# A change to a kernel

A Trainium2 kernel in raw Bass. Each change is traced through the code before it is run; then its result is given, and at the end why.

## The inputs

The reference program's inputs, by name, type and shape:

~~~text
x: float32 [50000, 96]
src: int32 [50000]
dst: int32 [50000]
edge_attr_32: float32 [50000, 32]
L0_gnn_W: float32 [96, 96]
L0_gnn_b: float32 [96]
L1_gnn_W1_msg: float32 [96, 96]
L1_gnn_W1_edge: float32 [32, 96]
L1_gnn_W1_root: float32 [96, 96]
L1_gnn_b1: float32 [96]
L1_gnn_W2_msg: float32 [96, 96]
L1_gnn_W2_edge: float32 [32, 96]
L1_gnn_W2_root: float32 [96, 96]
L1_gnn_b2: float32 [96]
L2_gnn_W: float32 [96, 96]
L2_gnn_b: float32 [96]
L3_gnn_W: float32 [96, 96]
L3_gnn_att_src: float32 [96]
L3_gnn_att_dst: float32 [96]
L3_gnn_bias: float32 [96]
~~~

## The kernel

This version passes the check below. Parts that the changes do not touch are left out, as marked.

~~~python
import numpy as np
import concourse.bass as bass
from concourse import mybir
from contextlib import ExitStack
F32 = mybir.dt.float32
I32 = mybir.dt.int32
F16 = mybir.dt.float16
ALU = mybir.AluOpType
ACT = mybir.ActivationFunctionType
D = 96
DE = 32
Q = 8
N_NODES = 50000
N_EDGES = 50000
RAW = 8
LATE = 43
K = 391
KP = K + K % 2
NP = 128 * K
EP = NP
NCH = (K + Q - 1) // Q
FIX = K
TR = EP + 128
YW = D + 2
COUNT, ROW = D, D + 1
BITS = 9
BIG = 1.0e38
FAR = 1 << 20
WHOLE = 1.5 * (1 << 23)
LN_EPS = 1e-5
MSG_EPS = 1e-7
LEAK = 0.01
LEAK_ATT = 0.2
LATE_COL = (NCH - 1) * Q
# ... lines 35 to 37 left out
class Stage(ExitStack):
    def __init__(self, nc):
        super().__init__()
        self.nc, self.sems = nc, []
    def sem(self, name):
        self.sems.append(self.enter_context(self.nc.semaphore(name)))
        return self.sems[-1]
def tiles(c):
    return min(Q, K - c * Q) if c < NCH else 1
def cols(c):
    first = c * Q if c < NCH else FIX
    return slice(first, first + tiles(c))
def rows(table, c):
    if c < NCH:
        return table[0:EP, :].rearrange("(p k) d -> p k d", p=128)[:, cols(c), :]
    return table[EP:TR, :].rearrange("(p k) d -> p k d", k=1)
STARTS = [b * Q for b in range(NCH - 1)] + [NCH * Q - 8, NCH * Q - 4, K, K + 1]
NL = len(STARTS) - 2
def width(c):
    return STARTS[c + 1] - STARTS[c]
def span(c):
    return slice(STARTS[c], STARTS[c + 1])
def part_of(table, c):
    if c < NL:
        return table[0:EP, :].rearrange("(p k) d -> p k d", p=128)[:, span(c), :]
    return table[EP:TR, :].rearrange("(p k) d -> p k d", k=1)
def sums_of(hist, c):
    return hist.rearrange("(p k) d -> p k d", p=128)[:, span(c), :]
def place(G, c):
    slot, first = STARTS[c] // Q % G.shape[1], STARTS[c] % Q
    return G[:, slot, first:first + width(c), :]
def fours(c):
    return sum((width(i) + 3) // 4 for i in range(c))
class Landed:
    def __init__(self, k, name, slots, first=0):
        self.first = first
        self.slots = [k.sem(f"{name}_gathered{s}") for s in range(slots)]
        self.late = [k.sem(f"{name}_late{c}") for c in range(NCH, NL)]
    def of(self, c):
        return self.slots[c % len(self.slots)] if c < NCH else self.late[c - NCH]
    def by(self, c):
        return 16 * ((c - self.first) // len(self.slots) * Q + width(c)) if c < NCH else 16 * width(c)
def entering(step):
    return range(NCH - 1, NL) if step == NCH - 1 else range(step, min(step + 1, NCH - 1))
def due(step, late):
    return [step] if 0 <= step < NL else [NL] if step == NL + late else []
def links(c, q):
    return STARTS[c] + q - c
def kept_before(s, slots):
    return sum(c % slots == s for c in range(NCH - 1))
def select_head(dve, k, F, tile, w):
    dve.tensor_scalar(F[:, 0, 0:w], F[:, 0, 0:w], k.head_early[:, 0:1], None, ALU.mult)
    dve.drain()
    for c in range(NCH - 1, NL):
        for q in range(width(c)):
            at = STARTS[c] + q
            dve.scalar_tensor_tensor(F[:, 0, 0:w], tile(c)[:, q, 0:w], k.dead[:, at:at + 1], F[:, 0, 0:w],
                                     ALU.mult, ALU.add)
            dve.drain()
def make_pick(dve, k):
    for q in range(K - LATE_COL):
        dve.tensor_scalar(k.pick[:, q, :], k.ident[:, :], k.dead[:, LATE_COL + q:LATE_COL + q + 1], None, ALU.mult)
def pick_head(pe, k, out, tile, w, begun):
    for c in range(NCH - 1, NL):
        for q in range(width(c)):
            at = STARTS[c] + q
            last = pe.matmul(out, k.pick[:, at - LATE_COL, :], tile(c)[:, q, 0:w],
                             start=not begun and at == LATE_COL, stop=at == K - 1)
    return last
def rounds(n, s, of):
    return (n - s + of - 1) // of
def clear(sp, sems):
    numbers = sorted(s.num for s in sems)
    firsts = [n for n in numbers if n - 1 not in numbers]
    lasts = [n for n in numbers if n + 1 not in numbers]
    for first, last in zip(firsts, lasts):
        sp.sem_clear(range(first, last + 1))
def turn(pe, psum, tile_of, n, ident):
    for q in range(n):
        last = pe.transpose(psum[0:D, q * 128:(q + 1) * 128], tile_of(q), ident[:, :])
    return last
def split(dve, v, hi, lo, t, ti):
    dve.tensor_scalar(t, v, 0.5, 1.0 / K, ALU.add, ALU.mult)
    dve.drain()
    dve.tensor_copy(ti, t)
    dve.drain()
    dve.tensor_copy(hi, ti)
    dve.drain()
    dve.tensor_tensor(lo, hi, t, ALU.is_gt)
    dve.drain()
    dve.tensor_tensor(hi, hi, lo, ALU.subtract)
    dve.drain()
    return dve.scalar_tensor_tensor(lo, hi, float(-K), v, ALU.mult, ALU.add)
def norm_stats(dve, tile_of, n, st, mv, u, done):
    for q in range(n):
        dve.bn_stats(st[:, q, :], tile_of(q))
    dve.drain()
    for q in range(n):
        last = dve.bn_aggr(mv[:, u, q, :], st[:, q, :])
    last.then_inc(done, 1)
def norm_shift(dve, mv, rstd, shift, u, n, done):
    dve.scalar_tensor_tensor(shift[:, u, 0:n], mv[:, u, 0:n, 0], -1.0, rstd[:, u, 0:n],
                             ALU.mult, ALU.mult).then_inc(done, 1)
def norm_apply(act, tile_of, out_of, rstd, shift, u, n):
    for q in range(n):
        last = act.activation(out_of(q), tile_of(q), ACT.Identity, bias=shift[:, u, q:q + 1],
                              scale=rstd[:, u, q:q + 1])
    return last
def segment_kernel(nc, x, src_k, dst_ext, dst_before, starts, edge_k, W0, b0, W1m, W1e, W1r, b1, W2m, W2e, W2r, b2,
                   Wg, bg, Wa, att, ba, out):
    ctx = ExitStack()
    with ctx:
        def sb(name, shape, dt=F32):
            return ctx.enter_context(nc.sbuf_tensor(name, shape, dt))
        def sem(name):
            return ctx.enter_context(nc.semaphore(name))
        dram = lambda name, shape: nc.dram_tensor(name, shape, F32).ap()
# ... lines 155 to 167 left out
        k.before = shared[:, 0:128]
# ... lines 169 to 173 left out
        k.pid_k = sb("pid_k", [128, 1])
        k.eps = sb("eps", [128, 1])
        k.msg_eps = sb("msg_eps", [128, 1])
        k.src = sb("src", [128, K], I32)
# ... lines 178 to 185 left out
        k.through = sb("through", [D, 128])
# ... lines 187 to 194 left out
        k.O = sb("O", [128, K + 1, D])
# ... lines 196 to 206 left out
def numbering(nc, k, stage, src_k, dst_ext, x, xraw):
    exact = lambda c: 4 if c % 5 == 1 else 3
    ctx = ExitStack()
    with ctx:
        def sb(name, shape, dt=F32):
            return ctx.enter_context(nc.sbuf_tensor("nu_" + name, shape, dt))
        def ps(name):
            return ctx.enter_context(nc.psum_tensor("nu_" + name, [128, 512], F32))
        def sem(name):
            return stage.sem("nu_" + name)
# ... lines 217 to 239 left out
        E = sb("E", [128, K])
        raw = sb("raw", [128, RAW, Q, D])
        psC, psU, psO = ps("psC"), ps("psU"), ps("psO")
        table = nc.dram_tensor("nu_table", (NP + K, 1), F32).ap()
# ... lines 244 to 312 left out
        def _(dve):
            dve.memset(k.eps[:, :], LN_EPS)
            dve.memset(k.msg_eps[:, :], MSG_EPS)
            dve.wait_ge(k.dst_in, 32)
# ... lines 317 to 340 left out
            def amounts():
                dve.memset(g[:, :], 0.0)
                dve.tensor_tensor(fp[:, :], k.pid_k[:, :], offs[:, :], ALU.subtract)
                dve.tensor_tensor(t[:, :], k.next_same[:, :], lasts[:, :], ALU.mult)
                dve.drain()
                dve.tensor_copy(first_free[:, :], fp[:, :]).then_inc(start_known, 1)
                dve.tensor_copy(amount[:, 0, :], t[:, :])
                dve.drain()
            def compress(b):
                step, a, z = 1 << b, amount[:, b % 2, :], amount[:, (b + 1) % 2, :]
                dve.tensor_scalar(moved[:, b, :], a, 31 - b, 31, ALU.logical_shift_left, ALU.arith_shift_right)
                dve.drain()
                dve.scalar_tensor_tensor(z, moved[:, b, :], -1, a, ALU.bitwise_xor, ALU.bitwise_and)
                dve.drain()
                dve.copy_predicated(z[:, 0:K - step], moved[:, b, step:K], a[:, step:K])
                dve.drain()
# ... lines 357 to 392 left out
        def _(act):
            act.wait_ge(consts, 7)
            act.wait_ge(keyed, 1)
            for c in range(NCH):
                if c >= 2:
                    act.wait_ge(tallied, c - 1)
                for q in range(exact(c), tiles(c)):
                    made = act.activation(hot_lo[:, c % 2, q, :], k.iota_lo[:, :], ACT.Sign,
                                          bias=from_lo[:, c * Q + q:c * Q + q + 1])
                made.then_inc(upto_ready, 1)
        @block.tensor
# ... lines 404 to 419 left out
def entry(nc, k, stage, x, dst_before, starts, xs):
    RING = 8
    HOT = 4
    NHOT = (K + HOT - 1) // HOT
    YRING = 4
    HELD_BACK = 36
    TILES = RAW * Q
    GROUPS = TILES // HOT
    LOOKS = 3
    ctx = ExitStack()
    with ctx:
        def sb(name, shape, dt=F32):
            return ctx.enter_context(nc.sbuf_tensor("en_" + name, shape, dt))
        def ps(name, banks=1):
            return ctx.enter_context(nc.psum_tensor("en_" + name, [128, banks * 512], F32))
        def sem(name):
            return stage.sem("en_" + name)
# ... lines 437 to 449 left out
        after = sb("after", [128, 128])
# ... lines 451 to 463 left out
        width = 2 * HOT * KP
# ... lines 465 to 492 left out
        floored = sem("floored")
        rooted = sem("rooted")
        placed_rows = sem("placed_rows")
        x_in = [sem(f"x_in{u}") for u in range(YRING)]
# ... lines 497 to 507 left out
            def load(c):
                u = c % YRING
                if c >= YRING:
                    sp.wait_ge(x_out[u], 16 * (c // YRING))
                sp.dma_start(y[:, u, 0:tiles(c), 0:D], rows(x, c)).then_inc(x_in[u], 16)
# ... lines 513 to 540 left out
        def _(dve):
# ... lines 542 to 608 left out
            def write_table(i, values):
                dve.tensor_copy(ti[:, 0:K], values)
                dve.drain()
                dve.tensor_scalar(low_bits[:, :], ti[:, 0:K], 255, None, ALU.bitwise_and)
                dve.drain()
                dve.tensor_copy(table[:, i, 1, 0:K], low_bits[:, :])
                dve.tensor_tensor(table[:, i, 0, 0:K], values, low_bits[:, :], ALU.subtract).then_inc(tabled, 1)
            def look(n):
                i, tile = n // TILES, n % TILES
                dve.wait_ge(spread, n + 1)
                dve.scalar_tensor_tensor(picked[:, n % LOOKS, 0:K], k.iota_lo[:, 0:K], s_lo[:, tile:tile + 1], psL[n % 2][:, 0:K],
                                         ALU.is_equal, ALU.mult, accum_out=found[:, i, tile:tile + 1])\
                   .then_inc(looked, 1)
            dve.memset(y[:, :, :, COUNT:COUNT + 1], 1.0)
            dve.scalar_tensor_tensor(k.hrow[:, :], k.pid[:, :], float(LATE_COL), dcol[:, :], ALU.mult, ALU.add)
            dve.scalar_tensor_tensor(k.carry_from[:, :], ends[:, 0, :], k.dstf[:, K - 1:K], k.before[:, :],
# ... lines 625 to 642 left out
            write_table(0, s_hi[:, :])
            dve.wait_ge(rooted, 1)
            dve.reciprocal(factor, inv_out[:, :])
            dve.wait_ge(tallied, NHOT + 1)
            dve.reciprocal(t[:, 0:K], psB[:, 0:K])
            dve.drain()
            dve.tensor_tensor(t[:, 0:K], t[:, 0:K], psA[:, 0:K], ALU.mult)
# ... lines 650 to 668 left out
            dve.wait_ge(raw_rooted, 1)
            dve.reciprocal(k.raw_factor[:, :], found[:, 0, :])
            dve.tensor_copy(k.src[:, 0:TILES], found[:, 1, :])
        @block.scalar
        def _(act):
            act.wait_ge(keyed, 1)
            for c in range(NHOT + 1):
                u, n = c % 2, hots(c)
                if c < NHOT:
                    if c >= 2:
                        act.wait_ge(s_tallied, c - 1)
                    for q in range(n):
                        made = act.activation(hot_s_lo[:, u, q, :], k.iota_lo[:, :], ACT.Sign,
                                              bias=s_from[:, c * HOT + q:c * HOT + q + 1])
                    made.then_inc(s_signs, 1)
                act.wait_ge(hot, c + 1)
                act.activation(hot_hi_p[:, u, 0:n, :], hot_hi[:, u, 0:n, :], ACT.Copy,
                               scale=k.pid[:, :] if c < NHOT else 128.0).then_inc(weighted_p, 1)
                if c < GROUPS:
                    act.wait_ge(src_turned, c + 1)
                    act.activation(turned_hi[:, c * HOT * 128:(c + 1) * HOT * 128], psT[:, :], ACT.Copy)\
                       .then_inc(src_copied, 1)
            act.wait_ge(floored, 1)
            act.activation(inv_out[:, :], s_hi[:, :], ACT.Sqrt).then_inc(rooted, 1)
            act.wait_ge(placed_rows, 1)
            for c in range(NCH):
# ... lines 695 to 698 left out
                if c == TILES // LOOKS + 4:
                    act.wait_ge(looked, TILES)
                    act.activation(found[:, 0, :], found[:, 0, :], ACT.Sqrt).then_inc(raw_rooted, 1)
        @block.tensor
        def _(pe):
# ... lines 704 to 720 left out
                                         start=c + q == 0, stop=c * HOT + q == K - 1)
                    done.then_inc(s_tallied, 1)
                pe.wait_ge(weighted_p, c + 1)
                pe.wait_ge(weighted_lo, c + 1)
                for q in range(n):
                    pe.matmul(psA[:, 0:KP], hot_hi_p[:, u, q, :], hot_lo[:, u, q, :], start=first and q == 0, stop=final)
                for q in range(n):
                    done = pe.matmul(psB[:, 0:KP], hot_hi[:, u, q, :], hot_lo[:, u, q, :],
                                     start=first and q == 0, stop=final)
                done.then_inc(tallied, 1)
            pe.wait_ge(src_copied, GROUPS)
            for i in range(2 * TILES):
                if i % TILES == 0:
                    pe.wait_ge(tabled, i // TILES + 1)
                if i >= 2:
                    pe.wait_ge(looked, i - 1)
                tile = i % TILES
                for part in range(2):
                    done = pe.matmul(psL[i % 2][:, 0:KP], turned_hi[:, tile * 128:(tile + 1) * 128],
                                     table[:, i // TILES, part, :], start=part == 0, stop=part == 1)
                done.then_inc(spread, 1)
def layer0(nc, k, stage, old, x, xraw, xs, hist, t1, r1, W0, b0, Wm, Wr, b):
    SLOTS = 4
    HALF = Q // 2
    ctx = ExitStack()
    with ctx:
        def sb(name, shape, dt=F32):
            return ctx.enter_context(nc.sbuf_tensor("l0_" + name, shape, dt))
        def ps(name, banks):
            return ctx.enter_context(nc.psum_tensor("l0_" + name, [128, banks * 512], F32))
        def sem(name):
            return stage.sem("l0_" + name)
        w0 = sb("w0", [D, D])
        b0r = sb("b0r", [128, D])
        no_head = sb("no_head", [128, 1])
        w = sb("w", [D + 1, 2 * D])
        G = sb("G", [128, SLOTS, Q, YW])
        F = sb("F", [128, 1, YW])
        inv = sb("inv", [128, 4, Q])
        st = sb("st", [128, Q, 6])
        mv = sb("mv", [128, 2, Q, 2])
        rstd = sb("rstd", [128, 2, Q])
        shift = sb("shift", [128, 2, Q])
        sT = sb("sT", [D, 2, Q * 128])
        xT = sb("xT", [D + 1, 2, Q * 128])
        tr_out = sb("tr_out", [128, 2, Q, 2 * D])
        psS, psX, psN, psP = ps("psS", 1), ps("psX", 1), ps("psN", 2), ps("psP", 4)
        N = psN[:, :].rearrange("p (q d) -> p q d", q=Q)
        P = psP[:, :].rearrange("p (b d) -> p b d", b=4)
        sums = psN[:, 512:512 + ROW]
        weights = sem("weights")
        gathered = Landed(k, "l0", SLOTS, RAW)
        raw_in = [sem(f"raw_in{s}") for s in range(SLOTS)]
        placed = [k.sem(f"l0_placed{c}") for c in range(LATE, NCH + 1)]
        kept = [sem(f"kept{s}") for s in range(SLOTS)]
        headed = k.sem("l0_headed")
        ready = sem("ready")
        chained = sem("chained")
        linked = sem("linked")
        carried = sem("carried")
        counted = sem("counted")
        turned_s = sem("turned_s")
        copied_s = sem("copied_s")
        mixed = sem("mixed")
        joined = sem("joined")
        measured = sem("measured")
        rooted = sem("rooted")
        factored = sem("factored")
        normed = sem("normed")
        turned_x = sem("turned_x")
        copied_x = sem("copied_x")
        multiplied = sem("multiplied")
        taken = sem("taken")
        stored = [sem(f"stored{u}") for u in range(2)]
        tile = lambda c: place(G, c) if c < NL else F[:, :, :]
        parts = lambda c: [range(a, min(a + HALF, width(c))) for a in range(0, width(c), HALF)]
        LAST = NL + 2
        block = ctx.enter_context(nc.Block())
        @block.sync
        def _(sp):
            clear(sp, old.sems)
            sp.dma_start(w0[:, :], W0).then_inc(weights, 16)
            sp.dma_start(w[0:D, 0:D], Wm).then_inc(weights, 16)
# ... lines 804 to 807 left out
            def load_raw(c):
                s = c % SLOTS
                if c >= SLOTS:
                    sp.wait_ge(turned_s, fours(c - SLOTS + 1))
                    sp.wait_ge(counted, c - SLOTS + 1)
                    sp.wait_ge(chained, c - SLOTS + 2)
                    sp.wait_ge(kept[s], 16 * (c // SLOTS))
                sp.dma_start(tile(c)[:, :, 0:D], raw_rows[:, c, :, :]).then_inc(raw_in[s], 16)
# ... lines 816 to 832 left out
        def _(pool):
# ... lines 834 to 839 left out
            for c in range(RAW, NL):
                s = c % SLOTS
                if SLOTS <= c < NCH:
                    pool.wait_ge(turned_s, fours(c - SLOTS + 1))
                    pool.wait_ge(counted, c - SLOTS + 1)
                    pool.wait_ge(chained, c - SLOTS + 2)
                    pool.wait_ge(kept[s], 16 * (c // SLOTS))
# ... lines 847 to 856 left out
        def _(dve):
            dve.memset(w[D:D + 1, 0:D], 0.0)
            dve.memset(xT[D:D + 1, :, :], 1.0).then_inc(ready, 1)
            make_pick(dve, k)
            dve.wait_ge(weights, 80)
            def chain(c):
                S = tile(c)
                if c < RAW:
                    dve.wait_ge(raw_in[c % SLOTS], 16 * (c // SLOTS + 1))
                    dve.memset(S[:, :, COUNT:YW], 1.0)
                    dve.tensor_tensor(S[:, :, 0:D], S[:, :, 0:D],
                                      k.raw_factor[:, span(c)].unsqueeze(2).to_broadcast([128, Q, D]), ALU.mult)
                else:
                    dve.wait_ge(gathered.of(c), gathered.by(c))
                    dve.tensor_copy(k.src[:, span(c)], S[:, :, ROW])
                dve.drain()
                for q in range(width(c)):
                    at = STARTS[c] + q
                    if at:
                        if q and at > 1:
                            dve.wait_ge(linked, links(c, q - 1))
                        before = S[:, q - 1, 0:ROW] if q else tile(c - 1)[:, width(c - 1) - 1, 0:ROW]
                        done = dve.scalar_tensor_tensor(S[:, q, 0:ROW], before, k.cont[:, at:at + 1],
                                                        S[:, q, 0:ROW], ALU.mult, ALU.add)
                        done.then_inc(linked if q < width(c) - 1 else chained, 1)
            def close():
                dve.wait_ge(headed, 16)
                dve.wait_ge(carried, 1)
                dve.scalar_tensor_tensor(F[:, 0, 0:ROW], F[:, 0, 0:ROW], k.head_early[:, 0:1], sums,
                                         ALU.mult, ALU.add).then_inc(chained, 1)
            def join(c):
                u, n, v = c % 2, width(c), inv[:, c % 4, 0:width(c)]
                block = STARTS[c] // Q if c < NL else NCH
                if c == NL or STARTS[c] % Q == 0:
                    if block < LATE:
                        early = k.early_placed
                        dve.wait_ge(early[block % len(early)], 128 * (block // len(early)) + 16 * tiles(block))
                    else:
                        dve.wait_ge(placed[block - LATE], 16 * tiles(block))
                    for q in range(0, tiles(block), 2):
                        a, n2 = cols(block).start + q, min(2, tiles(block) - q)
                        dve.tensor_tensor(k.O[:, a:a + n2, :], k.O[:, a:a + n2, :],
                                          b0r[:, :].unsqueeze(1).to_broadcast([128, n2, D]), ALU.add)
                dve.wait_ge(counted, c + 1)
                dve.reciprocal(v, v)
                dve.drain()
                if c < NL:
                    dve.tensor_tensor(v, v, k.lastok[:, span(c)], ALU.mult)
                    dve.drain()
                dve.wait_ge(mixed, c + 1)
                for q in range(n):
                    at = STARTS[c] + q
                    last = dve.scalar_tensor_tensor(k.O[:, at, :], N[:, q, 0:D], inv[:, c % 4, q:q + 1],
                                                    k.O[:, at, :], ALU.mult, ALU.add)
                last.then_inc(joined, 1)
                dve.drain()
                norm_stats(dve, lambda q: k.O[:, STARTS[c] + q, :], n, st, mv, u, measured)
            def factors(c):
                u, n = c % 2, width(c)
                dve.wait_ge(rooted, c + 1)
                dve.reciprocal(rstd[:, u, 0:n], rstd[:, u, 0:n])
                dve.drain()
                norm_shift(dve, mv, rstd, shift, u, n, factored)
            for t in range(LAST + 1):
                if t < NCH:
                    chain(t)
                if 1 <= t < NL + 2:
                    join(t - 1)
                    factors(t - 1)
                if t == NCH - 1:
                    for c in range(NCH, NL):
                        chain(c)
                if t == NCH:
                    close()
            dve.tensor_scalar(no_head[:, :], k.has_dead[:, :], -float(FAR), float(FAR), ALU.mult, ALU.add)
            dve.scalar_tensor_tensor(k.nidx[:, 0:K], k.dead[:, :], float(FAR), k.nidx[:, 0:K], ALU.mult, ALU.add)
            dve.drain()
            dve.tensor_tensor(k.nidx[:, FIX:FIX + 1], no_head[:, :], k.nidx[:, FIX:FIX + 1], ALU.add)
        @block.scalar
        def _(act):
            def count(c):
                act.wait_ge(chained, c + 1)
                if c >= 4:
                    act.wait_ge(joined, c - 3)
                act.activation(inv[:, c % 4, 0:width(c)], tile(c)[:, :, COUNT], ACT.Sqrt).then_inc(counted, 1)
            def root(c):
                u, n = c % 2, width(c)
                act.wait_ge(measured, c + 1)
                act.activation(rstd[:, u, 0:n], mv[:, u, 0:n, 1], ACT.Sqrt, bias=k.eps[:, :]).then_inc(rooted, 1)
            def apply(c):
                act.wait_ge(factored, c + 1)
                own = lambda q: k.O[:, STARTS[c] + q, :]
                norm_apply(act, own, own, rstd, shift, c % 2, width(c)).then_inc(normed, 1)
            def copy(c, i, psum, to, turned, multiplied, copied):
                part = parts(c)[i]
                lanes = slice(part[0] * 128, (part[-1] + 1) * 128)
                act.wait_ge(turned, fours(c) + i + 1)
                if c >= 2:
                    act.wait_ge(multiplied, c - 1)
                act.activation(to[0:D, c % 2, lanes], psum[0:D, 0:len(part) * 128], ACT.Copy).then_inc(copied, 1)
            def take(c):
                u = c % 2
                act.wait_ge(multiplied, c + 1)
                if c >= 2:
                    act.wait_ge(stored[u], 32 * (c // 2))
                if width(c) > 1:
                    to = tr_out[:, u, :, :].rearrange("p (b q) d -> p b (q d)", b=4)
                    for a in range(0, (width(c) + 1) // 2, 2):
                        z = min(a + 2, (width(c) + 1) // 2)
                        last = act.activation(to[:, a:z, :], P[:, a:z, 0:4 * D], ACT.Copy)
                    last.then_inc(taken, 1)
                else:
                    act.activation(tr_out[:, u, 0, :], P[:, 0, 0:2 * D], ACT.Copy).then_inc(taken, 1)
            act.wait_ge(ready, 1)
            for t in range(LAST + 1):
                for i in range(2):
                    if t >= 2 and i < len(parts(t - 2)):
                        copy(t - 2, i, psX, xT, turned_x, multiplied, copied_x)
                    if t < NL + 1 and i < len(parts(t)):
                        copy(t, i, psS, sT, turned_s, mixed, copied_s)
                if t < NL + 1:
                    count(t)
                if 1 <= t < NL + 2:
                    root(t - 1)
                    apply(t - 1)
                if t >= 2:
                    take(t - 2)
        @block.tensor
        def _(pe):
            pe.wait_ge(ready, 1)
            pe.wait_ge(weights, 80)
            def turn_half(c, i, psum, tile_of, copied, turned):
                part = parts(c)[i]
                if c + i:
                    pe.wait_ge(copied, fours(c) + i)
                turn(pe, psum, lambda q: tile_of(part[q]), len(part), k.ident).then_inc(turned, 1)
            def turn_s(c, i):
                pe.wait_ge(chained, c + 1)
                turn_half(c, i, psS, lambda q: tile(c)[:, q, 0:D], copied_s, turned_s)
            def turn_x(c, i):
                pe.wait_ge(normed, c + 1)
                turn_half(c, i, psX, lambda q: k.O[:, STARTS[c] + q, :], copied_x, turned_x)
            def mix(c):
                pe.wait_ge(copied_s, fours(c + 1))
                if c >= 1:
                    pe.wait_ge(joined, c)
                for q in range(width(c)):
                    last = pe.matmul(N[:, q, 0:D], sT[:, c % 2, q * 128:(q + 1) * 128], w0[:, :], start=True, stop=True)
                last.then_inc(mixed, 1)
            def multiply(c):
                pe.wait_ge(copied_x, fours(c + 1))
                if c >= 1:
                    pe.wait_ge(taken, c)
                for q in range(width(c)):
                    last = pe.matmul(P[:, q // 2, q % 2 * 2 * D:(q % 2 + 1) * 2 * D],
                                     xT[:, c % 2, q * 128:(q + 1) * 128], w[:, :], start=True, stop=True)
                last.then_inc(multiplied, 1)
# ... lines 1014 to 1028 left out
def layer1(nc, k, stage, old, name, table, root_rows, hist, edge_k, We, to, node):
    first = name == "a"
    SLOTS = 4
    HELD = 3
    PACK = Q // 2
    ctx = ExitStack()
    with ctx:
        def sb(tag, shape, dt=F32):
            return ctx.enter_context(nc.sbuf_tensor(f"l1{name}_{tag}", shape, dt))
        def ps(tag, banks):
            return ctx.enter_context(nc.psum_tensor(f"l1{name}_{tag}", [128, banks * 512], F32))
        def sem(tag):
            return stage.sem(f"l1{name}_{tag}")
        we = sb("we", [PACK * DE, PACK * D])
        G = sb("G", [128, SLOTS, Q, D])
        F = sb("F", [128, 1, D])
        R = sb("R", [128, HELD, Q, D])
# ... lines 1046 to 1048 left out
        if first:
# ... lines 1050 to 1054 left out
            P = psP[:, :].rearrange("p (q d) -> p q d", q=Q)
            leaked = psT[:, :].rearrange("p (q d) -> p q d", q=Q)[:, :, 0:D]
        else:
            st = sb("st", [128, Q, 6])
            mv = sb("mv", [128, 2, Q, 2])
            lg = sb("lg", [128, 2, Q])
            rstd = sb("rstd", [128, 2, Q])
            shift = sb("shift", [128, 2, Q])
            m, leaked = (ps(tag, 2)[:, :].rearrange("p (q d) -> p q d", q=Q)[:, :, 0:D] for tag in ("psM", "psL"))
            t_out = sb("t_out", [128, 2, Q, 2 * D])
        WAYS = 1 if first else 2
        psE = [ps(f"psE{u}", 2) for u in range(WAYS)]
        E = [half[:, :].rearrange("p (q d) -> p q d", q=Q) for half in psE]
# ... lines 1068 to 1089 left out
        else:
            measured, rooted, factored, normed = sem("measured"), sem("rooted"), sem("factored"), sem("normed")
            relued, exped, weighted = sem("relued"), sem("exped"), sem("weighted")
        tile = lambda c: place(G, c) if c < NL else F[:, :, :]
        V = lambda c: E[STARTS[c] // Q % WAYS][:, STARTS[c] % Q:STARTS[c] % Q + width(c), 0:D]
        LAST = NL + 1
# ... lines 1096 to 1107 left out
            def load(c):
                for h in range(2) if c < NCH else []:
                    if c >= 1:
                        sp.wait_ge(edged, 2 * (c - 1) + h + 1)
                    sp.dma_start(edge[:, h, :], edge_k[c, h]).then_inc(edge_in[h], 16)
                if c >= HELD:
                    sp.wait_ge(turned if first else joined, c - HELD + 1)
                sp.dma_start(R[:, c % HELD, 0:width(c), :], part_of(root_rows, c)).then_inc(rows_in[c % HELD], 16)
            def store(c):
                u, n = c % 2, width(c)
                if first:
                    sp.wait_ge(taken_t, c + 1)
                    sp.dma_start(part_of(to[0], c), t_out[:, u, 0:n, :]).then_inc(stored[u], 16)
                    sp.wait_ge(taken_r, c + 1)
                    sp.dma_start(part_of(to[1], c), r_out[:, u, 0:n, :]).then_inc(stored[u], 16)
                else:
                    sp.wait_ge(weighted, c + 1)
                    sp.dma_start(part_of(to[0], c), t_out[:, u, 0:n, :]).then_inc(stored[u], 16)
            def keep(h):
                sp.wait_ge(chained, h + 1)
                sp.dma_start(sums_of(hist, h), tile(h)).then_inc(kept[STARTS[h] // Q % SLOTS], 16)
# ... lines 1129 to 1158 left out
        def _(dve):
# ... lines 1160 to 1164 left out
            def chain(c):
                S = tile(c)
# ... lines 1167 to 1201 left out
            def join(c):
# ... lines 1203 to 1220 left out
                else:
# ... lines 1222 to 1224 left out
                    dve.drain()
                    norm_stats(dve, lambda q: k.O[:, STARTS[c] + q, :], n, st, mv, c % 2, measured)
            def factors(c):
                dve.wait_ge(rooted, c + 1)
                norm_shift(dve, mv, rstd, shift, c % 2, width(c), factored)
            def weigh(c):
                u, n = c % 2, width(c)
                dve.wait_ge(exped, c + 1)
                dve.scalar_tensor_tensor(t_out[:, u, 0:n, D:2 * D], m[:, 0:n, :], MSG_EPS, t_out[:, u, 0:n, 0:D],
                                         ALU.add, ALU.mult).then_inc(weighted, 1)
# ... lines 1235 to 1254 left out
        def _(act):
            if not first:
                act.preload_act_table_set("natural_log_exp_and_others")
            act.wait_ge(ready, 1)
            def copy(c):
                act.wait_ge(turned, c + 1)
                if c >= 1:
                    act.wait_ge(multiplied, c)
                act.activation(xT[0:D, 0:width(c) * 128], psT[0:D, 0:width(c) * 128], ACT.Copy).then_inc(copied, 1)
            def take(c):
                u, n = c % 2, width(c)
                act.wait_ge(multiplied, c + 1)
                if c >= 2:
                    act.wait_ge(stored[u], 32 * (c // 2))
                act.activation(t_out[:, u, 0:n, :], P[:, 0:n, 0:D], ACT.Copy).then_inc(taken_t, 1)
                act.activation(r_out[:, u, 0:n, :], P[:, 0:n, D:2 * D], ACT.Copy).then_inc(taken_r, 1)
            def root(c):
                u, n = c % 2, width(c)
                act.wait_ge(measured, c + 1)
                act.activation(lg[:, u, 0:n], mv[:, u, 0:n, 1], ACT.Ln, bias=k.eps[:, :])
                act.drain()
                act.activation(rstd[:, u, 0:n], lg[:, u, 0:n], ACT.Exp, scale=-0.5).then_inc(rooted, 1)
            def apply(c):
                u, n = c % 2, width(c)
                act.wait_ge(factored, c + 1)
                own = lambda q: k.O[:, STARTS[c] + q, :]
                norm_apply(act, own, own, rstd, shift, u, n).then_inc(normed, 1)
                act.drain()
                if c >= 1:
                    act.wait_ge(weighted, c)
                act.activation(m[:, 0:n, :], k.O[:, span(c), :], ACT.Relu).then_inc(relued, 1)
                act.drain()
                if c >= 2:
                    act.wait_ge(stored[u], 16 * (c // 2))
                act.activation(t_out[:, u, 0:n, 0:D], m[:, 0:n, :], ACT.Exp, bias=k.msg_eps[:, :]).then_inc(exped, 1)
            for t in range(LAST + 1):
                if first:
# ... lines 1292 to 1319 left out
            def close():
                pe.wait_ge(chained, NL)
                pe.transpose(psE[0][0:D, 0:128], tile(NL - 1)[:, width(NL - 1) - 1, :], k.ident[:, :]).then_inc(ends_turned, 1)
                pick_head(pe, k, psE[0][:, 512:512 + D], tile, D, False).then_inc(picked, 1)
                pe.wait_ge(ends_chained, 1)
                pe.transpose(psE[0][:, 128:128 + D], chain_out[:, 0:128], k.ident[0:D, 0:D]).then_inc(carried, 1)
            def turn_rows(c):
                pe.wait_ge(joined, c + 1)
                if c >= 1:
                    pe.wait_ge(copied, c)
                turn(pe, psT, lambda q: R[:, c % HELD, q, :], width(c), k.ident).then_inc(turned, 1)
            def multiply(c):
                pe.wait_ge(copied, c + 1)
                if c >= 1:
                    pe.wait_ge(taken_r, c)
                for q in range(width(c)):
                    last = pe.matmul(P[:, q, 0:2 * D], xT[:, q * 128:(q + 1) * 128], w[:, :], start=True, stop=True)
                last.then_inc(multiplied, 1)
# ... lines 1338 to 1347 left out
def layer2(nc, k, stage, old, table, hist, t4, Wg, bg, Wa, att, ba):
    SLOTS = 3
    W2 = 2 * D
    ctx = ExitStack()
    with ctx:
        def sb(name, shape, dt=F32):
            return ctx.enter_context(nc.sbuf_tensor("l2_" + name, shape, dt))
        def ps(name, banks):
            return ctx.enter_context(nc.psum_tensor("l2_" + name, [128, banks * 512], F32))
        def sem(name):
            return stage.sem("l2_" + name)
# ... lines 1359 to 1362 left out
        G = sb("G", [128, SLOTS, Q, W2])
        F = sb("F", [128, 1, W2])
        inv = sb("inv", [128, 2, Q, D])
        vT = sb("vT", [D + 1, Q * 128])
        xT = sb("xT", [D + 1, Q * 128])
        st = sb("st", [128, Q, 6])
        mv = sb("mv", [128, 2, Q, 2])
        lg = sb("lg", [128, 2, Q])
        rstd = sb("rstd", [128, 2, Q])
        shift = sb("shift", [128, 2, Q])
        t_out = sb("t_out", [128, 2, Q, D + 2])
        psT, psX, psN, psP = ps("psT", 2), ps("psX", 2), ps("psN", 2), ps("psP", 2)
        N = psN[:, :].rearrange("p (q d) -> p q d", q=Q)
        W4 = D + 2
        PACK = 5
# ... lines 1378 to 1381 left out
        def parts(n):
            return [(0, min(n, PACK), P0)] + ([(PACK, n, P1)] if n > PACK else [])
# ... lines 1384 to 1399 left out
        measured = sem("measured")
        rooted = sem("rooted")
        factored = sem("factored")
        normed = sem("normed")
# ... lines 1404 to 1410 left out
        LATE = 0
        LAST = NL + LATE + 5
# ... lines 1413 to 1450 left out
        def _(dve):
# ... lines 1452 to 1458 left out
            def chain(c):
                S = tile(c)
# ... lines 1461 to 1471 left out
            def close():
                dve.wait_ge(headed, 16)
                dve.wait_ge(carried, 1)
                dve.scalar_tensor_tensor(F[:, 0, :], F[:, 0, :], k.head_early[:, 0:1], sums,
                                         ALU.mult, ALU.add).then_inc(chained, 1)
            def divide(c):
                v = shares[:, 0:width(c), :]
                dve.wait_ge(inverted, c + 1)
                dve.tensor_tensor(v, v, tile(c)[:, :, D:W2], ALU.mult)
            def join(c):
                u, n = c % 2, width(c)
                dve.drain()
                if c < NL:
                    for q in range(n):
                        at = STARTS[c] + q
                        last = dve.scalar_tensor_tensor(inv[:, u, q, :], shares[:, q, :], k.lastok[:, at:at + 1],
                                                        k.O[:, at, :], ALU.mult, ALU.add)
                else:
                    last = dve.tensor_tensor(inv[:, u, 0:n, :], shares[:, 0:n, :], k.O[:, span(c), :], ALU.add)
                last.then_inc(joined, 1)
            def add(c):
                n = width(c)
                dve.wait_ge(mixed, c + 1)
                dve.tensor_tensor(k.O[:, span(c), :], k.O[:, span(c), :], N[:, 0:n, 0:D], ALU.add).then_inc(added, 1)
            def measure(c):
                u, n = c % 2, width(c)
                dve.drain()
                norm_stats(dve, lambda q: k.O[:, STARTS[c] + q, :], n, st, mv, u, measured)
            def factors(c):
                dve.wait_ge(rooted, c + 1)
                norm_shift(dve, mv, rstd, shift, c % 2, width(c), factored)
            def take_own(c):
                dve.wait_ge(taken, c + 1)
                dve.tensor_copy(k.own[:, span(c), :], t_out[:, c % 2, 0:width(c), D:D + 2]).then_inc(taken_own, 1)
# ... lines 1506 to 1523 left out
        def _(act):
            def invert(c):
                v = shares[:, 0:width(c), :]
                act.wait_ge(chained, c + 1)
                if c >= 1:
                    act.wait_ge(copied_v, c)
                act.activation(v, tile(c)[:, :, 0:D], ACT.Ln)
                act.drain()
                act.activation(v, v, ACT.Exp, scale=-1.0).then_inc(inverted, 1)
            def copy_v(c):
                act.wait_ge(turned_v, c + 1)
                if c >= 1:
                    act.wait_ge(mixed, c)
                act.activation(vT[0:D, 0:width(c) * 128], psT[0:D, 0:width(c) * 128], ACT.Copy).then_inc(copied_v, 1)
            def root(c):
                u, n = c % 2, width(c)
                act.wait_ge(measured, c + 1)
                act.activation(lg[:, u, 0:n], mv[:, u, 0:n, 1], ACT.Ln, bias=k.eps[:, :])
                act.drain()
                act.activation(rstd[:, u, 0:n], lg[:, u, 0:n], ACT.Exp, scale=-0.5).then_inc(rooted, 1)
            def apply(c):
                act.wait_ge(factored, c + 1)
                own = lambda q: k.O[:, STARTS[c] + q, :]
                norm_apply(act, own, own, rstd, shift, c % 2, width(c)).then_inc(normed, 1)
            def copy_x(c):
                act.wait_ge(turned_x, c + 1)
                if c >= 1:
                    act.wait_ge(multiplied, c)
                act.activation(xT[0:D, 0:width(c) * 128], psX[0:D, 0:width(c) * 128], ACT.Copy).then_inc(copied_x, 1)
            def take(c):
                u, n = c % 2, width(c)
                act.wait_ge(multiplied, c + 1)
                if c >= 2:
                    act.wait_ge(stored[u], 16 * (c // 2))
                    act.wait_ge(taken_own, c - 1)
                for a, z, P in parts(n):
                    last = act.activation(t_out[:, u, a:z, :], P[:, 0:z - a, :], ACT.Copy)
                last.then_inc(taken, 1)
            act.preload_act_table_set("natural_log_exp_and_others")
            act.wait_ge(ready, 2)
            for t in range(LAST + 1):
# ... lines 1565 to 1577 left out
        def _(pe):
# ... lines 1579 to 1584 left out
            def turn_v(c):
                pe.wait_ge(joined, c + 1)
                if c >= 1:
                    pe.wait_ge(copied_v, c)
                turn(pe, psT, lambda q: inv[:, c % 2, q, :], width(c), k.ident).then_inc(turned_v, 1)
            def mix(c):
                pe.wait_ge(copied_v, c + 1)
                if c >= 1:
                    pe.wait_ge(added, c)
                for q in range(width(c)):
                    last = pe.matmul(N[:, q, 0:D], vT[:, q * 128:(q + 1) * 128], wg[:, :], start=True, stop=True)
                last.then_inc(mixed, 1)
            def turn_x(c):
                pe.wait_ge(normed, c + 1)
                if c >= 1:
                    pe.wait_ge(copied_x, c)
                turn(pe, psX, lambda q: k.O[:, STARTS[c] + q, :], width(c), k.ident).then_inc(turned_x, 1)
            def multiply(c):
                pe.wait_ge(copied_x, c + 1)
                if c >= 1:
                    pe.wait_ge(taken, c)
                for a, z, P in parts(width(c)):
                    for q in range(a, z):
                        last = pe.matmul(P[:, q - a, :], xT[:, q * 128:(q + 1) * 128], w4[:, :],
                                         start=True, stop=True)
                last.then_inc(multiplied, 1)
# ... lines 1611 to 1623 left out
def layer3(nc, k, stage, t4, hist, out):
    SLOTS = 4
    W3 = D + 1
    SCORE, TOP = D, D + 1
    ctx = ExitStack()
    with ctx:
        def sb(name, shape, dt=F32):
            return ctx.enter_context(nc.sbuf_tensor("l3_" + name, shape, dt))
        def ps(name):
            return ctx.enter_context(nc.psum_tensor("l3_" + name, [128, 512], F32))
        def sem(name):
            return stage.sem("l3_" + name)
        G = sb("G", [128, SLOTS, Q, YW])
        F = sb("F", [128, 1, YW])
        H = sb("H", [128, 2, Q, YW])
# ... lines 1639 to 1652 left out
        X = sb("X", [128, 128])
        XT = sb("XT", [128, 128])
        fixed_top = sb("fixed_top", [128, 4])
        e_out = sb("e_out", [128, 3, Q, D])
        st = sb("st", [128, Q, 6])
        mv = sb("mv", [128, 2, Q, 2])
        rstd = sb("rstd", [128, 2, Q])
        shift = sb("shift", [128, 2, Q])
        psR, psX, psF, psK = ps("psR"), ps("psX"), ps("psF"), ps("psK")
        ex = psK[:, 0:2 * 4 * Q].rearrange("p (u i q) -> p u i q", u=2, i=4)
        share = psK[:, 2 * 4 * Q:2 * 6 * Q].rearrange("p (u i q) -> p u i q", u=2, i=2)
        psY = ctx.enter_context(nc.psum_tensor("l3_psY", [128, 1024], F32))
        psB = ctx.enter_context(nc.psum_tensor("l3_psB", [128, 1024], F32))
# ... lines 1666 to 1688 left out
        measured = sem("measured")
        rooted = sem("rooted")
        factored = sem("factored")
        normed = sem("normed")
        scattered = [k.sem(f"l3_scattered{u}") for u in range(2)]
        tile = lambda c: place(G, c) if c < NL else F[:, :, :]
        LAST = NL + 1
        block = ctx.enter_context(nc.Block())
        @block.sync
        def _(sp):
            for t in range(NL + 2):
                if t < NL + 1:
                    if t >= 2:
                        sp.wait_ge(mixed, t - 1)
                    sp.dma_start(H[:, t % 2, 0:width(t), :], part_of(t4, t)).then_inc(rows_in[t % 2], 16)
                c = t - 1
                if 0 <= c < NCH - 1:
                    sp.wait_ge(chained, c + 1)
                    sp.dma_start(sums_of(hist, c), tile(c)).then_inc(kept[STARTS[c] // Q % SLOTS], 16)
        @block.gpsimd
        def _(pool):
            def gather(c):
                s = c % SLOTS
                if SLOTS <= c < NCH:
                    pool.wait_ge(joined, c - SLOTS + 1)
                    pool.wait_ge(chained, c - SLOTS + 2)
                    pool.wait_ge(kept[s], 16 * (c // SLOTS))
                for q in range(width(c)):
                    at = STARTS[c] + q
                    pool.indirect_dma_start(tile(c)[:, q, :], None, t4,
                                            bass.IndirectOffsetOnAxis(k.src[:, at:at + 1], 0))\
                        .then_inc(gathered.of(c), 16)
            def head():
                for s in range(SLOTS):
                    pool.wait_ge(kept[s], 16 * kept_before(s, SLOTS))
                pool.indirect_dma_start(F[:, 0, :], None, hist, bass.IndirectOffsetOnAxis(k.hrow[:, 0:1], 0))\
                    .then_inc(headed, 16)
            def scatter(c):
                u = c % 2
                pool.wait_ge(normed, c + 1)
                for q in range(width(c)):
                    at = STARTS[c] + q
                    pool.indirect_dma_start(out, bass.IndirectOffsetOnAxis(k.nidx[:, at:at + 1], 0),
                                            k.O[:, at, :], None, bounds_check=NP - 1,
                                            oob_is_err=False).then_inc(scattered[u], 16)
# ... lines 1734 to 1743 left out
        def _(dve):
# ... lines 1745 to 1760 left out
            def score(c):
                u, at, n = c % 2, STARTS[c], width(c)
                S = tile(c)
# ... lines 1764 to 1781 left out
            def compare(c):
                u, n = c % 2, width(c)
                dve.tensor_tensor(mx[:, u, 0:n], dd[:, u, 2, 0:n], own_score[:, span(c)], ALU.max)
                dve.drain()
                dve.tensor_tensor(dd[:, u, 2, 0:n], dd[:, u, 2, 0:n], mx[:, u, 0:n], ALU.subtract)
                dve.tensor_tensor(dd[:, u, 3, 0:n], own_score[:, span(c)], mx[:, u, 0:n], ALU.subtract)\
                   .then_inc(scored, 1)
# ... lines 1789 to 1824 left out
            def close():
                dve.wait_ge(turned, 1)
                dve.tensor_copy(XT[:, :], psX[:, 0:128]).then_inc(copied, 1)
                dve.wait_ge(carried, 1)
                dve.wait_ge(exped, NL + 1)
                dve.scalar_tensor_tensor(F[:, 0, 0:W3], F[:, 0, 0:W3], diag[:, 0:1], psF[:, 0:W3],
                                         ALU.mult, ALU.add).then_inc(chained, 1)
                dve.drain()
            def weigh(c):
# ... lines 1834 to 1839 left out
                dve.drain()
                dve.reciprocal(total[:, 0:n], total[:, 0:n])
                dve.drain()
                dve.tensor_tensor(share[:, u, :, 0:n], ex[:, u, 2:4, 0:n],
                                  total[:, 0:n].unsqueeze(1).to_broadcast([128, 2, n]), ALU.mult)\
                   .then_inc(weighed, 1)
            def join(c):
                u, n = c % 2, width(c)
                shared = lambda i: share[:, u, i, 0:n].unsqueeze(2).to_broadcast([128, n, D])
                mine = e_out[:, c % 3, 0:n, :]
                dve.drain()
                dve.tensor_tensor(neighbours[:, 0:n, :], tile(c)[:, :, 0:D], shared(0), ALU.mult)
                if c >= 3:
                    dve.wait_ge(normed, c - 2)
                dve.wait_ge(rows_in[u], 16 * (c // 2 + 1))
                dve.tensor_tensor(mine, H[:, u, 0:n, 0:D], shared(1), ALU.mult).then_inc(mixed, 1)
                dve.drain()
                dve.tensor_tensor(mine, neighbours[:, 0:n, :], mine, ALU.add).then_inc(joined, 1)
            def measure(c):
                u, n = c % 2, width(c)
                dve.wait_ge(tanhed, c + 1)
                dve.tensor_tensor(e_out[:, c % 3, 0:n, :], tanhs[:, 0:n, :], k.O[:, span(c), :], ALU.add)\
                   .then_inc(summed, 1)
                dve.drain()
                norm_stats(dve, lambda q: e_out[:, c % 3, q, :], n, st, mv, u, measured)
            def factors(c):
                u, n = c % 2, width(c)
                dve.wait_ge(rooted, c + 1)
                dve.reciprocal(rstd[:, u, 0:n], rstd[:, u, 0:n])
                dve.drain()
                norm_shift(dve, mv, rstd, shift, u, n, factored)
            for t in range(LAST + 1):
                if t < NL:
# ... lines 1873 to 1885 left out
        def _(act):
            def exps(c):
                u, n = c % 2, width(c)
                act.wait_ge(scored, c + 1)
                if c >= 2:
                    act.wait_ge(weighed, c - 1)
                act.activation(ex[:, u, :, 0:n], dd[:, u, :, 0:n], ACT.Exp).then_inc(exped, 1)
            def close():
                u = NL % 2
                act.wait_ge(maxed, 1)
                act.activation(X[:, :], X[:, :], ACT.Exp, bias=fixed_top[:, 2:3]).then_inc(weighted, 1)
                act.activation(diag[:, 0:1], fixed_top[:, 3:4], ACT.Exp)
                act.wait_ge(scored, NL + 1)
                act.wait_ge(weighed, NL - 1)
                act.activation(ex[:, u, 2:4, 0:1], dd[:, u, 2:4, 0:1], ACT.Exp).then_inc(exped, 1)
            def tanh(c):
                u, n = c % 2, width(c)
                act.wait_ge(joined, c + 1)
                if c >= 1:
                    act.wait_ge(summed, c)
                act.activation(tanhs[:, 0:n, :], e_out[:, c % 3, 0:n, :], ACT.Tanh).then_inc(tanhed, 1)
            def root(c):
                u, n = c % 2, width(c)
                act.wait_ge(measured, c + 1)
                act.activation(rstd[:, u, 0:n], mv[:, u, 0:n, 1], ACT.Sqrt, bias=k.eps[:, :]).then_inc(rooted, 1)
            def apply(c):
                u, n = c % 2, width(c)
                act.wait_ge(factored, c + 1)
                norm_apply(act, lambda q: e_out[:, c % 3, q, :], lambda q: k.O[:, STARTS[c] + q, :], rstd, shift, u, n)\
                    .then_inc(normed, 1)
            for t in range(LAST + 1):
# ... lines 1917 to 1926 left out
        def _(pe):
            pe.wait_ge(fixed_ready, 1)
            pe.matmul(psR[:, 0:1], k.carry_into[:, :], fixed[:, :], start=True, stop=True).then_inc(started, 1)
            pe.wait_ge(diagonal, 1)
            pe.matmul(psR[:, 128:256], ones[:, :], diag[:, :], start=True, stop=True).then_inc(spread_top, 1)
            pe.wait_ge(weighted, 1)
            pe.transpose(psX[:, 0:128], X[:, :], k.ident[:, :]).then_inc(turned, 1)
            pe.wait_ge(copied, 1)
            pe.wait_ge(chained, NL)
            pe.matmul(psF[:, 0:W3], XT[:, :], tile(NL - 1)[:, width(NL - 1) - 1, 0:W3], start=True, stop=True)\
              .then_inc(carried, 1)
def kernel(**inputs):
# ... lines 1939 to 1942 left out
    def put(name, array):
        arrays[name] = np.ascontiguousarray(array)
        return nc.dram_tensor(name, arrays[name].shape, mybir.dt.from_np(arrays[name].dtype),
                              kind="ExternalInput").ap()
# ... lines 1947 to 1965 left out
    out = nc.dram_tensor("out", (NP, D), F32, kind="ExternalOutput").ap()
# ... lines 1967 to 1970 left out
~~~

## The check

Each version is built for the chip and then run in the instruction-level simulator with its race detector on. The run must end, and the outputs must be finite and agree with the reference within bounds. A version can fail by a data race, a semaphore race, a deadlock, NaN or inf, wrong values, a read of memory that it has not written, or a refusal by the build. The simulator fills memory that was never written with NaN and refuses most reads of bytes that still belong to an earlier tile.

## Change 1, to the kernel above

~~~diff
--- before.py
+++ after.py
@@ -759,6 +759,7 @@
         inv = sb("inv", [128, 4, Q])
         st = sb("st", [128, Q, 6])
         mv = sb("mv", [128, 2, Q, 2])
+        lg = sb("lg", [128, 4, Q])
         rstd = sb("rstd", [128, 2, Q])
         shift = sb("shift", [128, 2, Q])
         sT = sb("sT", [D, 2, Q * 128])
@@ -898,8 +899,6 @@
                         dve.tensor_tensor(k.O[:, a:a + n2, :], k.O[:, a:a + n2, :],
                                           b0r[:, :].unsqueeze(1).to_broadcast([128, n2, D]), ALU.add)
                 dve.wait_ge(counted, c + 1)
-                dve.reciprocal(v, v)
-                dve.drain()
                 if c < NL:
                     dve.tensor_tensor(v, v, k.lastok[:, span(c)], ALU.mult)
                     dve.drain()
@@ -914,8 +913,6 @@
             def factors(c):
                 u, n = c % 2, width(c)
                 dve.wait_ge(rooted, c + 1)
-                dve.reciprocal(rstd[:, u, 0:n], rstd[:, u, 0:n])
-                dve.drain()
                 norm_shift(dve, mv, rstd, shift, u, n, factored)
             for t in range(LAST + 1):
                 if t < NCH:
@@ -938,11 +935,15 @@
                 act.wait_ge(chained, c + 1)
                 if c >= 4:
                     act.wait_ge(joined, c - 3)
-                act.activation(inv[:, c % 4, 0:width(c)], tile(c)[:, :, COUNT], ACT.Sqrt).then_inc(counted, 1)
+                act.activation(lg[:, c % 2, 0:width(c)], tile(c)[:, :, COUNT], ACT.Ln)
+                act.drain()
+                act.activation(inv[:, c % 4, 0:width(c)], lg[:, c % 2, 0:width(c)], ACT.Exp, scale=-0.5).then_inc(counted, 1)
             def root(c):
                 u, n = c % 2, width(c)
                 act.wait_ge(measured, c + 1)
-                act.activation(rstd[:, u, 0:n], mv[:, u, 0:n, 1], ACT.Sqrt, bias=k.eps[:, :]).then_inc(rooted, 1)
+                act.activation(lg[:, 2 + u, 0:n], mv[:, u, 0:n, 1], ACT.Ln, bias=k.eps[:, :])
+                act.drain()
+                act.activation(rstd[:, u, 0:n], lg[:, 2 + u, 0:n], ACT.Exp, scale=-0.5).then_inc(rooted, 1)
             def apply(c):
                 act.wait_ge(factored, c + 1)
                 own = lambda q: k.O[:, STARTS[c] + q, :]
@@ -967,6 +968,7 @@
                     last.then_inc(taken, 1)
                 else:
                     act.activation(tr_out[:, u, 0, :], P[:, 0, 0:2 * D], ACT.Copy).then_inc(taken, 1)
+            act.preload_act_table_set("natural_log_exp_and_others")
             act.wait_ge(ready, 1)
             for t in range(LAST + 1):
                 for i in range(2):
~~~

### Trace

1. The hunks, all in `layer0`.
- Hunk 1 adds the SBUF tensor `lg`, shape [128, 4, Q], fp32.
- Hunk 2 removes `dve.reciprocal(v, v)` and a `dve.drain()` from `join`. It touches `inv`, `counted`.
- Hunk 3 removes the reciprocal of `rstd` and a drain from `factors`. It touches `rstd`, `mv`, `shift`, `rooted`.
- Hunk 4 turns the Sqrt of `count` into Ln to `lg[:, c % 2]`, a drain, and Exp to `inv[:, c % 4]` with `counted`. It turns the Sqrt of `root` into Ln to `lg[:, 2 + u]`, a drain, and Exp to `rstd[:, u]` with `rooted`.
- Hunk 5 adds `act.preload_act_table_set("natural_log_exp_and_others")`.

2. Constants. K = 391, NCH = 49. STARTS holds 0, 8, …, 376 (48 entries), then 384, 388, 391, 392, so it has 52 entries and NL = 50. width(0..47) = 8, width(48) = 4, width(49) = 3, width(50) = 1, LAST = 52.

3. Space and bounds. `lg` costs 4·8·4 = 128 bytes per partition. The full total cannot be formed, since most allocations are left out. Indices are c % 2 in {0, 1} and 2 + u in {2, 3}, all below 4, and the widths are at most 8. The name `l0_lg` clashes with no other name in `layer0`.

4. Who writes `lg` before it is read, and is reuse ordered? Only ScalarE touches it.
- Step t = 0: `count(0)` does Ln to slot 0, drain, Exp from slot 0.
- t = 1: `count(1)` uses slot 1, `root(0)` uses slot 2.
- t = 2: `count(2)` uses slot 0, `root(1)` uses slot 3.
- t = 50: `count(50)` uses slot 0 with width 1, `root(49)` uses slot 3 with width 3.
- t = 51: `root(50)` uses slot 2.
Each Exp reads exactly the columns its Ln wrote, with `act.drain()` between them. The Trainium skill, page "PSUM — Partial Sum Buffer", states that a drain waits for the engine to go fully idle, which closes the read-after-write. Between the Exp of `count(c)` and the Ln of `count(c+2)` stands the drain of `count(c+1)`. Between the Exp of `root(c)` and the Ln of `root(c+2)` stands the drain of `root(c+1)`. The write-after-read is ordered too.

5. `inv` across engines. The Exp now carries `counted`, and `join` waits `counted >= c + 1` before touching `v`. The slot `c % 4` is rewritten after `act.wait_ge(joined, c - 3)`, so `count(4)` waits for `join(0)`. That wait precedes the Ln and therefore the Exp. The SP and Pool waits `counted >= c - SLOTS + 1` protect the read of the COUNT column of `G`. That read is now the Ln, finished by the drain before the Exp increments. Counts per call stay at 1.

6. Hunk 3: did the drain in `factors` order anything besides the reciprocal? `norm_shift` reads `mv[:, u]`, written by `bn_aggr` on VectorE in `join(c)`. The last `bn_aggr` increments `measured`, `root(c)` waits `measured >= c + 1`, and `factors` waits `rooted >= c + 1`. The read follows the write by that chain. `rstd[:, u]` is written by ScalarE and read after `rooted`. Its rewrite in `root(c+2)` comes after `apply(c)` waited on `factored >= c + 1` and after the new drains. `shift[:, u]` is rewritten in `factors(c+2)` after `rooted >= c + 3`, whose Exp follows a drain issued after `apply(c)`. No ordering is lost here.

7. Hunk 2: what did the removed drain in `join` order? Before it stands the bias loop, taken when `c == NL or STARTS[c] % Q == 0`:
`dve.tensor_tensor(k.O[:, a:a + n2, :], k.O[:, a:a + n2, :], b0r…, ALU.add)`, with no `then_inc`.
After it stands
`dve.scalar_tensor_tensor(k.O[:, at, :], N[:, q, 0:D], inv[…], k.O[:, at, :], ALU.mult, ALU.add)`,
which reads and writes the same columns of `k.O` on the same engine. The old drain was unconditional and lay between the two.

8. Trips with c < NL. For c = 0, 25 and 48 the bias adds are followed by `if c < NL:` with the `lastok` multiply and `dve.drain()`. That drain separates the adds from the reads of `k.O`, and the multiply from the pointer read of `inv`. For c = 49, STARTS = 388 and 388 % 8 = 4, so there is no bias add. Columns 388..390 were biased in `join(48)` (block 48, tiles = min(8, 391 − 384) = 7), several drains earlier. These trips are ordered.

9. The last trip, c = NL = 50, reached at t = 51 since `1 <= t < NL + 2`. Here block = NCH = 49, tiles(49) = 1, cols(49).start = FIX = 391, so a = 391 and n2 = 1. STARTS[50] = 391. The VectorE stream is now:
- wait `placed[49 - 43]` ≥ 16
- add `b0r` into `k.O[:, 391:392, :]`
- wait `counted` ≥ 51
- the `c < NL` branch is skipped, and its drain with it
- wait `mixed` ≥ 51
- `scalar_tensor_tensor` reads and writes `k.O[:, 391, :]`.
The two datapath instructions are neighbours, on the same 96 floats.

10. Can either wait order them? The add increments nothing, so a chain would need a later VectorE increment before the read, and there is none between them. `counted` = 51 comes from `count(50)`, which waits `chained >= 51`. The final `chained` increment on VectorE is that of `close()` at t = NCH = 49, two steps before `join(50)`. `mixed` = 51 comes from `mix(50)`, which waits `copied_s` and `joined >= 50`, given by `join(49)`. Both waits rest on work older than the add. The order of the TensorE loop is left out, but it cannot tie `mix(50)` to an instruction that signals nothing. The Trainium skill, page "VectorE: DVE Perf Modes", warns that the per-op pipeline flush does not make a same-engine read-after-write safe, and that a consecutive op without a semaphore read stale tail data on trn2. The pair is an unordered read-after-write on SBUF.

11. Values. exp(−0.5·ln x) equals 1/sqrt(x), so `inv` and `rstd` keep their meaning. A count of 0 would give ln 0 = −inf and then +inf, and the old 1/sqrt(0) was +inf as well, so no new non-finite case arises in `inv`. The variance plus 1e-5 is positive. The Trainium skill, page "ScalarE: Activation LUTs", gives exp an error of at most a few hundred ULP, a relative error near 1e-5, and puts exp and ln in this one set with copy and identity in every set.

12. Hunk 5 and legality. All new operands are fp32 SBUF with an immediate scale and a [128, 1] bias, which ACTIVATE accepts. The preload adds no wait and touches no tensor. No wait threshold changed and no increment was added or removed, so no deadlock or semaphore race is introduced.

13. Weighing. `lg`, `inv`, `rstd` and `shift` are ordered, the values are equivalent, and the build should accept 128 more bytes. One fault remains and is present on every schedule: in `join(50)` the bias add to `k.O[:, 391, :]` and the following `scalar_tensor_tensor` on the same bytes have lost their only drain. The forecast is a data race reported on that VectorE pair, near the end of `layer0`.

Verdict before the run: it fails with a data race (chance of passing: 10 in 100).

### Result

The version failed with a data race.

~~~text
RaceCondition: Single-core race (core 0)
READ(O) without proper synchronization with prior op WRITE(O) which is DVE instruction #3040, but this READ is only synchronized with DVE instructions through #3038.
Prior Instruction I-11262 : DVE TensorTensor wait:S[l0_placed49]>=16 out=[dt.float32@O_set+37536:[[37632, 128], [1, 96]]] in=[dt.float32@O_set+37536:[[37632, 128], [1, 96]], dt.float32@l0_b0r_set:[[96, 128], [1, 96]]] op=AluOpType.add 
Current Instruction I-11265 : DVE TensorScalarPtr wait:S[l0_mixed]>=51 out=[dt.float32@O_set+37536:[[37632, 128], [1, 96]]] in=[dt.float32@l0_psN_set:[[1024, 128], [1, 96]], dt.float32@l0_inv_set+16:[[32, 128], [1, 1]], dt.float32@O_set+37536:[[37632, 128], [1, 96]]] op0=AluOpType.mult reverse0=False op1=AluOpType.add reverse1=False apply_transpose=False is_tensor_scalar_addr=False is_scalar_tensor_tensor=True is_tensor_tensor_scan=False negate_second_output=False  update:S[l0_joined]++1
~~~

## Trying a fix

Steps 9 and 10 found this. I-11262 is DVE #3040, the bias add after `l0_placed49`. I-11265 is the `scalar_tensor_tensor` after `l0_mixed` >= 51, synchronized only through #3038. Offset 37536 is 391 * 96, column `FIX` of `k.O`. A drain for `c == NL` is missing.

~~~diff
--- before.py
+++ after.py
@@ -902,5 +902,5 @@
                 if c < NL:
                     dve.tensor_tensor(v, v, k.lastok[:, span(c)], ALU.mult)
-                    dve.drain()
+                dve.drain()
                 dve.wait_ge(mixed, c + 1)
                 for q in range(n):
~~~

The drain now runs on every trip of `join`, after the bias adds and before `k.O` is read, and still follows the `lastok` multiply. In `factors`, `measured` and `rooted` order `mv`, so no drain is needed there. No count, wait or allocation changes. The remaining risk is a fault that the stopped run hid, in the Ln and Exp values or in lines left out; nothing printed points to one. Chance of passing: 93 in 100.

The patched version passed the check.

The run confirms that the unconditional drain removes the reported race and that no other fault stops the check; the patched version was not run on a chip. The patch cures the fault. It adds no order on trips with `c < NL`, where the same drain already ran, and one drain at `c == NL`. The whole Ln and Exp form is kept, and no other printed place needs mending. The hunk in `factors` passed only together with the rest.

## Why change 1 failed

The deciding rule: a same-engine read-after-write on VectorE needs explicit ordering. The race detector enforces it, and the page cited in step 10 states that the per-op flush does not make it safe. Before the change, the unconditional drain after `dve.reciprocal(v, v)` protected these lines.

A chip is exposed too: that page measured stale tail data on trn2, so part of the bias could be lost. The wait on `mixed` may hide the window by timing.

The trace in hindsight. Steps 7 to 10 decided it and hold: step 7 asked what else the removed drain ordered, and step 9 ran c = 50, where the remaining drain is skipped. Step 10 met the left-out TensorE loop and argued without it, which the message bore out. The patched version keeps the Ln and Exp form, `lg` and the preload, so its pass settles for the check the space left unsummed in step 3 and the accuracy and zero-count points of step 11.

To carry over. When a change deletes a VectorE op together with its drain, list every earlier write that the drain also separated from a later read. Run the trip on which a remaining conditional drain is skipped, here the last one.
